# A change to a kernel

A Trainium2 kernel in raw Bass. Each change is traced through the code before it is run; then its result is given, and at the end why.

## The inputs

From the reference program:

~~~python
kernel_name = 'mk_seq_preln_d1_jaxref_r8_34a9e8'
~~~

The reference program's inputs, by name, type and shape:

~~~text
L0_attn_x: float32 [4, 1024, 128]
L0_attn_ln1_g: float32 [128]
L0_attn_ln1_b: float32 [128]
L0_attn_ln2_g: float32 [128]
L0_attn_ln2_b: float32 [128]
L0_attn_Wqkv: float32 [128, 384]
L0_attn_Wo: float32 [128, 128]
L0_attn_W1: float32 [128, 512]
L0_attn_b1: float32 [512]
L0_attn_W2: float32 [512, 128]
L0_attn_b2: float32 [128]
L0_ffn_Wq: float32 [128, 128]
L0_ffn_bq: float32 [128]
L0_ffn_Wk: float32 [128, 128]
L0_ffn_bk: float32 [128]
L0_ffn_Wv: float32 [128, 128]
L0_ffn_bv: float32 [128]
L0_ffn_Wo: float32 [128, 128]
L0_ffn_bo: float32 [128]
L0_ffn_Wg: float32 [128, 8]
L0_ffn_bg: float32 [8]
L0_ffn_W1: float32 [8, 128, 512]
L0_ffn_b1: float32 [8, 512]
L0_ffn_W2: float32 [8, 512, 128]
L0_ffn_b2: float32 [8, 128]
L0_ffn_g1: float32 [128]
L0_ffn_be1: float32 [128]
L0_ffn_g2: float32 [128]
L0_ffn_be2: float32 [128]
~~~

## The kernel

This version passes the check below. Parts that the changes do not touch are left out, as marked.

~~~python
from contextlib import ExitStack
import numpy as np
import concourse.bass as bass
from concourse import mybir
F32 = mybir.dt.float32
BF16 = mybir.dt.bfloat16
U32 = mybir.dt.uint32
I32 = mybir.dt.int32
ALU = mybir.AluOpType
ACT = mybir.ActivationFunctionType
AX = mybir.AxisListType
P = 128
B, S, D = 4, 1024, 128
# ... lines 14 to 16 left out
HG = 4
NG = B * H // HG
NQT = S // P
G = 512
GT = G // P
HALVES = S // G
# ... lines 23 to 26 left out
LOW = -3.0e38
# ... lines 28 to 45 left out
STAGE_TILES = ((0, ST), (0, TILES), (TILES, ST))
# ... lines 47 to 49 left out
KS = NS * DH
MAX_ROWS = 3
# ... lines 52 to 55 left out
M0, M1 = KS, KS + MAX_ROWS
MAX_COLS = MAX_ROWS * (HG // 2) * NQT
HALF = P // 2
PAIRS = HG // 2
PARTS = PAIRS
NRING = 9
RING = 2 * NRING
QB = 3
# ... lines 64 to 80 left out
def attention_plan(causal):
    chunks = []
    for qt in range(NQT):
        for kh in range(HALVES):
            width = min(G, (qt + 1) * P - kh * G) if causal else G
            if width <= 0:
                continue
            masked = causal and kh == qt // GT
            for pair in range(PAIRS):
                chunks.append((qt, pair, kh, width, masked))
    steps = []
    for qh in range(HALVES):
        n = (qh + 1) * GT if causal else NQT
        for kt in range(n):
            diagonal = causal and kt >= qh * GT
            steps.append((qh, kt, (kt - qh * GT) * P if diagonal else 0, diagonal, kt == 0, kt == n - 1))
    products = []
    for k, (_, _, c0, _, first, last) in enumerate(steps):
        parts = PARTS if G - c0 > G // PARTS else 1
        w = (G - c0) // parts
        for part in range(parts):
            products.append((PAIRS * k + (part if parts > 1 else PAIRS - 1), k, c0, part * w, w, first and part == 0,
                             last and part == parts - 1))
    n, units = len(chunks), PAIRS * len(steps)
    stream = [("chunk", 1, c) for c in range(LEAD, n)] + [("chunk", 2, c) for c in range(LEAD)]
    beside = {n - LEAD - 1: ("maxima", 1, 0), n - LEAD - 1 + COVER: ("transposes", 1, 0)}
    order, c = [], 0
    for u in range(units):
        order.append(("unit", 0, u))
        while c < (u + 1) * n // units:
            order.append(stream[c])
            if c in beside:
                order.append(beside[c])
            c += 1
        for v, product in enumerate(products):
            if (product[0] + BEHIND) % units == u:
                order.append(("values", -((product[0] + BEHIND) // units), v))
    return chunks, steps, products, order
def build(nc, t, out):
    with ExitStack() as ctx:
# ... lines 121 to 137 left out
        def tokens(dram_ap, b, half):
            return dram_ap[bass.ds(b * S + half * G, G), :].rearrange("(t p) d -> p t d", p=P)
# ... lines 140 to 142 left out
        later_keys = sb("later_keys", [P, 2, P], BF16)
# ... lines 144 to 164 left out
        later_all = sb("later_all", [P, P], BF16)
# ... lines 166 to 170 left out
        heads_in = sb("heads_in", [P, HG, G])
        heads_tok = sb("heads_tok", [P, GT, D])
        headsT = sb("headsT", [P, G])
        yT = sb("yT", [P, G])
        hT = sb("hT", [P, G])
# ... lines 176 to 179 left out
        parts = sb("parts", [P, 3, 2, G], BF16)
        v_all = sb("v_all", [P, NG * NQT * HG * DH])
        front = sb("front", [P, 4, G])
# ... lines 183 to 200 left out
        earlier = sb("earlier", [P, E, E])
# ... lines 202 to 220 left out
        k_work = sb("k_work", [P, QB, 2 * S], BF16)
        k_rows = [k_work[:, i, :].rearrange("p (l s) -> p l s", l=2) for i in range(QB)]
        q_work = sb("q_work", [P, QB, 2 * S], BF16)
        q_rows = [q_work[:, i, :].rearrange("p (l s) -> p l s", l=2) for i in range(QB)]
        xz = sb("xz", [P, GT, D])[:, :, :]
        xa = sb("xa", [P, GT, D])[:, :, :]
        v_ones = [sb(f"v_ones{i}", [P, NQT, HG, 32]) for i in range(QB)]
        probs = sb("probs", [P, NRING, 2, G])
# ... lines 229 to 233 left out
        first_offset = sb("first_offset", [P, 2, 2, GT])
# ... lines 235 to 245 left out
        row_max = sb("row_max", [P, 2, PAIRS, NQT, HALVES])
# ... lines 247 to 250 left out
        o_sums = sb("o_sums", [P, HALVES, G])
        banks03 = ctx.enter_context(nc.psum_tensor("banks03", [P, 4, G], F32))
        banks46 = ctx.enter_context(nc.psum_tensor("banks46", [P, EXP_BANKS, G], F32))
        bank = [banks03[:, i, :] for i in range(4)] + [banks46[:, i, :] for i in range(EXP_BANKS)]
        bank += [ctx.enter_context(nc.psum_tensor("bank7", [P, G], F32))[:, :]]
# ... lines 256 to 258 left out
        set_up = sem("set_up")
        loaded_rope = sem("loaded_rope")
        loaded_masks = sem("loaded_masks")
        ones_set = sem("ones_set")
# ... lines 263 to 270 left out
        class Project:
# ... lines 272 to 299 left out
            def rope(self, dve, n, half):
# ... lines 301 to 303 left out
                for i in range(4):
# ... lines 305 to 308 left out
                    table = rope[a][:, i % 2, half * G:(half + 1) * G]
                    if a == 1:
                        dve.tensor_tensor(to, src, table, ALU.mult).then_inc(s["products"], 1)
                    else:
                        dve.scalar_tensor_tensor(to, src, b_qk[:, i:i + 1], table, ALU.add, ALU.mult).then_inc(s["products"], 1)
            def rotate(self, dve, n):
# ... lines 315 to 318 left out
                dve.tensor_tensor(rot[:, :, :], t_cos[:, :, :], t_sin[:, :, :], ALU.add).then_inc(s["rot"], 1)
# ... lines 320 to 362 left out
            def store(self, sp, n, part):
# ... lines 364 to 366 left out
                for place in range(len(STORED)):
                    if STORED[place] == part:
                        d = dram[f"qk{a}"][place, :, b * HG:(b + 1) * HG, :, :, :].rearrange("i g r d (l s) -> (g r d l) i s", l=2)
                        sp.dma_start(d[:, :, half * G:(half + 1) * G], parts[:, part, :, :]).then_inc(self.stored[part], 16)
        proj = {a: Project(a) for a in (1, 2)}
        class Attention:
            def __init__(self, a):
                self.a = a
                self.causal = a == 1
                self.chunks, self.steps, self.products, self.order = attention_plan(self.causal)
                self.nc, self.ns = len(self.chunks), len(self.steps)
# ... lines 378 to 383 left out
                self.slots = [("chunk", 0, c) for c in range(LEAD)]
                for i in range(-1, NG):
                    for what, ahead, c in self.order:
                        if what == "chunk" and i + ahead < NG:
                            self.slots.append((what, i + ahead, c))
                        if what == "unit" and (i, c) in self.banked:
                            self.slots.append((*self.banked[i, c], 0))
                self.slot_of = {event: n for n, event in enumerate(self.slots)}
                self.ring = []
                for i in range(-1, NG):
                    for what, ahead, c in self.order:
                        if what == "unit" and i >= 0:
                            self.ring += [("exp", i * self.ne + 2 * c + par) for par in range(2)]
                            if (i, c) in self.turned:
                                q, k = self.turned[i, c]
                                self.ring.append(("turn", HALVES * q + k))
                        if what == "transposes" and i + ahead < NG:
                            self.ring.append(("max", i + ahead))
                self.ring_of = {event: n for n, event in enumerate(self.ring)}
                names = ("v_in", "chunk", "chunk_max", "maxima", "max_T", "max_out", "max_in",
                         "scores", "exps", "values", "sums")
                self.masked = [u for u in range(self.nu) if self.steps[u // PAIRS][3]]
                if self.causal:
                    names += ("blanked",)
                self.s = {x: sem(f"attend{a}_{x}") for x in names}
                self.rows_in = [sem(f"attend{a}_rows_in{i}") for i in range(QB)]
                self.out = [sem(f"attend{a}_out{i}") for i in range(HALVES)]
            def buf_of(self, what, g, c):
                return chunk_buf[self.slot_of[what, g, c] % CHUNK_BUFS]
# ... lines 413 to 416 left out
            def load(self, sp, i):
                buf = i % QB
                for part in range(MAX_ROWS):
                    sp.wait_ge(proj[self.a].stored[part], 16 * STORED.count(part) * (proj[self.a].base + HALVES * (i // HG + 1)))
                for i_qk, (tile, runs) in enumerate(((q_work, Q_RUNS), (k_work, K_RUNS))):
                    for par in range(2):
                        for slot, first, count in runs:
                            r = par * HALF + slot * DH
                            sp.dma_start(tile[r:r + count * DH, buf, :],
                                         dram[f"qk{self.a}"][first:first + count, i_qk, i, par, :, :]).then_inc(self.rows_in[buf], 16)
# ... lines 427 to 443 left out
            def sp_maxima(self, sp, i):
                sp.wait_ge(self.s["max_out"], i + 1)
                for par in range(2):
                    to = q_work[par * HALF + M0:par * HALF + M1, i % QB, :].rearrange("c (n s) -> c n s", s=P)
                    sp.dma_start(to, max_T[par * MAX_COLS:(par + 1) * MAX_COLS, :]).then_inc(self.s["max_in"], 16)
            def sp(self, sp, between=None, before=None):
                self.sp_maxima(sp, 0)
                for i in range(NG - 1):
# ... lines 452 to 454 left out
                    if i + QB < NG:
                        sp.wait_ge(self.s["scores"], (i + 1) * self.ne)
                        self.load(sp, i + QB)
# ... lines 458 to 463 left out
            def pe(self, pe, front=None, between=None, turn=None):
                s = self.s
                def free(slot):
                    if slot < CHUNK_BUFS:
                        return
                    what, g, c = self.slots[slot - CHUNK_BUFS]
                    if what == "chunk":
                        pe.wait_ge(s["chunk_max"], g * self.nc + c + 1)
                    elif what == "product":
                        pe.wait_ge(end["xc"], HALVES * (g + 1))
                    elif what == "turn":
                        pe.wait_ge(end["x1T"], HALVES * (g + 1))
                    elif what == "logits":
                        pe.wait_ge(end["gate"], HALVES * (g + 1))
                    else:
                        pe.wait_ge(end["slots"], g + 1)
                def ring_free(what, n):
                    x = self.ring_of[what, n]
                    if x < EXP_BANKS:
                        return
                    before, m = self.ring[x - EXP_BANKS]
                    if before == "exp":
                        pe.wait_ge(s["exps"], m + 1)
                    elif before == "max":
                        pe.wait_ge(s["max_out"], m + 1)
                    else:
                        pe.wait_ge(end["x1T"], m + 1)
                def chunk(g, c):
                    qt, pair, kh, width, masked = self.chunks[c]
                    q, k, to = q_rows[g % QB], k_rows[g % QB], self.buf_of("chunk", g, c)
                    if c == 0:
                        pe.wait_ge(self.rows_in[g % QB], 16 * ROW_LOADS * (g // QB + 1))
                    free(self.slot_of["chunk", g, c])
                    for par in range(2):
                        r = par * HALF
                        last = pe.matmul(to[:, par, 0:width], q[r:r + M0, pair, qt * P:(qt + 1) * P],
                                         k[r:r + M0, pair, kh * G:kh * G + width], start=True, stop=not masked)
                    if masked:
                        for half in range(2):
                            for par in range(2):
                                r, c0 = par * HALF, half * HALF
                                last = pe.matmul(to[:, par, width - P + c0:width], half_ident[r:r + HALF, half, :],
                                                 later_keys[r:r + HALF, half, c0:P], start=False, stop=half == 1)
                    last.then_inc(s["chunk"], 1)
                def maxima(g):
                    pe.wait_ge(s["maxima"], 5 * (g + 1))
                    ring_free("max", g)
                    pe.transpose(self.max_bank(g), max_parts[:, :, :, :].rearrange("p j c n -> p (j c n)"),
                                 ident_b[:, :]).then_inc(s["max_T"], 1)
                def unit(i, u):
                    qh, kt, c0, *_ = self.steps[u // PAIRS]
                    pair = u % PAIRS
                    q, k = q_rows[i % QB], k_rows[i % QB]
                    if u == 0:
                        pe.wait_ge(s["max_in"], 32 * (i + 1))
                    first = i * self.ne + 2 * u
                    to = [self.ring_bank("exp", first + par) for par in range(2)]
                    for par in range(2):
                        r = par * HALF
                        ring_free("exp", first + par)
                        pe.matmul(to[par][:, 0:G - c0], k[r:r + M1, pair, kt * P:(kt + 1) * P],
                                  q[r:r + M1, pair, qh * G + c0:(qh + 1) * G], start=True, stop=True).then_inc(s["scores"], 1)
                def values(i, v):
                    _, k, c0, c1, w, start, stop = self.products[v]
                    qh, kt, _, masked, *_ = self.steps[k]
                    e = i * self.ne + HG * k
                    pe.wait_ge(s["exps"], e + HG)
                    if masked:
                        pe.wait_ge(s["blanked"], i * len(self.masked) + self.masked.index(PAIRS * k + PAIRS - 1) + 1)
# ... lines 533 to 535 left out
                        pe.wait_ge(s["sums"], HALVES * i + qh)
                    for j in range(HG):
                        last = pe.matmul(bank[7][32 * j:32 * j + 32, c0 + c1:c0 + c1 + w],
                                         v_ones[i % QB][:, kt, j, :],
                                         prob_slots[:, (e + j) % RING, c1:c1 + w], start=start, stop=stop)
                    last.then_inc(s["values"], 1)
                for c in range(LEAD):
                    chunk(0, c)
                for i in range(-1, NG + 1):
                    for what, ahead, n in self.order:
                        if what == "unit" and 0 <= i < NG:
                            unit(i, n)
                            if (i, n) in self.banked:
                                free(self.slot_of[(*self.banked[i, n], 0)])
                                front(*self.banked[i, n])
                            if (i, n) in self.turned:
                                q, k = self.turned[i, n]
                                ring_free("turn", HALVES * q + k)
                                turn(q, k)
                            if between:
                                between(i, n)
                        if what == "values" and 0 <= i + ahead < NG:
                            values(i + ahead, n)
                        if what == "chunk" and i + ahead < NG:
                            chunk(i + ahead, n)
                        if what == "transposes" and i + ahead < NG:
                            maxima(i + ahead)
            def dve(self, dve, between=None):
                s = self.s
                def chunk(g, c):
                    qt, pair, kh, width, _ = self.chunks[c]
                    if c == 0 and g:
                        dve.wait_ge(s["maxima"], 5 * (g - 1) + 1)
                    dve.wait_ge(s["chunk"], g * self.nc + c + 1)
                    dve.tensor_reduce(row_max[:, :, pair, qt, kh], self.buf_of("chunk", g, c)[:, :, 0:width],
                                      AX.X, ALU.max).then_inc(s["chunk_max"], 1)
                def maxima(g):
                    dve.wait_ge(s["chunk_max"], (g + 1) * self.nc)
                    if g:
                        dve.wait_ge(s["maxima"], 5 * g)
                    dve.tensor_reduce(top_max[:, :, :], row_max[:, :, :, :, :].rearrange("p j l t h -> p j (l t) h"), AX.X,
                                      ALU.max).then_inc(s["maxima"], 1)
                dve.memset(row_max[:, :, :, :, :], LOW).then_inc(maxima_cleared, 1)
                dve.wait_ge(maxima_cleared, self.a)
                for c in range(LEAD):
                    chunk(0, c)
                for i in range(-1, NG):
                    for what, ahead, n in self.order:
                        if what == "unit" and i % HG == 1 and i > 1 and n == self.nu * 2 // 3:
                            self.reciprocals(dve, i // HG - 1)
                        if what == "unit" and i >= 0 and between:
                            between(i, n)
                        if what == "maxima" and i + ahead < NG:
                            maxima(i + ahead)
                        if what == "chunk" and i + ahead < NG:
                            chunk(i + ahead, n)
            def act(self, act, between=None):
                s = self.s
                def maxima(g):
                    act.wait_ge(s["max_T"], g + 1)
                    if g:
                        act.wait_ge(s["max_in"], 32 * g)
                    act.activation(max_T[:, :], self.max_bank(g), ACT.Copy).then_inc(s["max_out"], 1)
                def unit(i, u):
                    width = G - self.steps[u // PAIRS][2]
                    for e in (i * self.ne + 2 * u, i * self.ne + 2 * u + 1):
# ... lines 602 to 607 left out
                        act.activation(prob_slots[:, e % RING, 0:width], self.ring_bank("exp", e)[:, 0:width],
                                       ACT.Exp, scale=SCALE).then_inc(s["exps"], 1)
                def sums(i, u):
# ... lines 611 to 613 left out
                    (v, (unit, k, *_)), = lasts
# ... lines 615 to 631 left out
            def pool(self, pool, between=None):
                s = self.s
                def v_in(g):
                    if g >= QB:
                        pool.wait_ge(s["values"], (g - QB + 1) * self.nv)
                    pool.wait_ge(proj[self.a].s["v_kept"], proj[self.a].base + HALVES * (g // HG + 1))
                    src = v_all[:, bass.ts(g, NQT * HG * DH)].rearrange("p (k j d) -> p k j d", k=NQT, j=HG)
                    pool.tensor_copy(v_ones[g % QB][:, :, :, 0:DH], src).then_inc(s["v_in"], 1)
                def store(i, qh):
                    pool.wait_ge(s["sums"], HALVES * i + qh + 1)
                    d = dram[f"o{self.a}"][i:i + 1, :, qh * G:(qh + 1) * G].rearrange("o p s -> (o p) s")
# ... lines 643 to 655 left out
                def blank(i, u):
                    e = i * self.ne + 2 * u
                    pool.wait_ge(s["exps"], e + 2)
                    here = prob_slots[:, e % RING:e % RING + 2, 0:P]
                    pool.affine_select(here, here, [[0, 2], [1, P]], ALU.is_ge, 0.0, base=0,
# ... lines 661 to 663 left out
                for i in range(NG if self.causal else 0):
                    for u in range(self.nu):
                        if u == self.nu - LEAD and i + 1 < NG:
                            maxima(i + 1)
                        if u in self.masked:
# ... lines 669 to 718 left out
        LOAD_FROM = GROUPS - QB
# ... lines 720 to 751 left out
        y_rows = [x[:, i, :].bitcast(F32) for x in (k_work, q_work) for i in range(QB)]
        y_kept = [x[:, i * SIDES * D:(i + 1) * SIDES * D] for x in y_rows for i in range(4)]
        y_late = [x[:, :, :, :].rearrange("p a b c -> p (a b c)")[:, i * SIDES * D:(i + 1) * SIDES * D]
                  for x in v_ones for i in range(4)]
# ... lines 756 to 760 left out
        def front_bank(stage, q, k):
            if q < JOINED and stage == "turn":
                return attend[2].ring_bank("turn", HALVES * q + k)
            return bank[6 + k] if q == B - 1 else attend[2].buf_of(stage, q, 0)[:, k, :]
        def rank_bank(stage):
            return bank[6] if stage == STAGES - 1 else attend[2].buf_of("ranks", stage, 0)[:, 0, :]
        def hidden(m, f):
            return bank[2 * (m % 2) + f // 2][:, f % 2 * SIDES * P:(f % 2 + 1) * SIDES * P]
        def flat(tile):
            return tile.rearrange("p t d -> p (t d)")
        SCALE_AT, PRODUCT_AT, ADD_AT, ADD_LATE, APPLY_AT, TURN_AT = 4, 5, 5, 6, (7, 8), 8
        X1T_AT, LOGITS_AT, GATE_AT, X1_AT = 8, 9, 9, (10, 11)
        CHOOSE_AT, RANKS_AT, SORT_AT, SHARE_AT = 9, 10, 10, 12
        ROWS_FROM, ROWS_LATE = BLOCKS - 3, (2, 2, 1)
        LOAD_AT, COMBINE_AT, MOMENTS_LATE = (4, 8, 12, 16, 18, 21), (8, 13, 17, 22), (9, 14, 18)
        NORMAL_AT, FINISH_AT, OUT_AT = (13, 18, 22), (14, 19), (15, 20)
        ROWS_FROM, ROWS_LATE = BLOCKS - 3, (2, 2, 1)
        FOLD_UNIT, PRODUCT_FIRST, APPLY_FIRST, TURN_FIRST, INPUT_FIRST = 2, 8, 14, 17, 19
        block = ctx.enter_context(nc.Block())
        early, masks, late = [], [], []
        early += [(ident[:, :], t["ident"])]
        for i, x in enumerate(("ln1_g", "ln1_b", "ln2_g", "ln2_b")):
            early.append((cols1[:, i:i + 1], t[x].rearrange("(d o) -> d o", o=1)))
        early += [(w_qk[1][:, :, :], t["w_qk1"]), (w_v[1][:, :], t["w_v1"])]
        late += [(w_qk[2][:, :, :], t["w_qk2"]), (rope[2][:, :, :], t["rope2"]), (w_v[2][:, :], t["w_v2"])]
        for a in (1, 2):
            late.append((w_o[a][:, :], t[f"w_o{a}"]))
        for r in (0, HALF):
            for tile, x in ((half_ident, "ident_b"), (later_keys, "later_keys"), (later_keys_T, "later_keys_T")):
                masks.append((tile[r:r + HALF, :, :], t[x].rearrange("(h p) k -> p h k", h=2)))
        masks.append((ident_b[:, :], t["ident_b"]))
        late += [(iota_e[:, :], t["iota_e"]), (b_qk[:, :], t["b_qk"])]
        late.append((bv_col[:, :], t["bv"].rearrange("(d o) -> d o", o=1)))
        late.append((b2_rows[:, 0, :], t["b2"].rearrange("(o d) -> o d", o=1).broadcast_to([P, D])))
        late.append((bo_rows[:, 0, :], t["bo"].rearrange("(o d) -> o d", o=1).broadcast_to([P, D])))
        late.append((bg_rows[:, 0, :], t["bg"].rearrange("(o e) -> o e", o=1).broadcast_to([P, E])))
        late.append((later_all[:, :], t["later_keys"]))
        for i, x in enumerate(("g1", "be1")):
            late.append((cols2[:, i:i + 1], t[x].rearrange("(d o) -> d o", o=1)))
        for i, x in enumerate(("g1", "be1", "g2", "be2")):
            late.append((ln_rows[:, i, :], t[x].rearrange("(o d) -> o d", o=1).broadcast_to([P, D])))
        late += [(w1[:, :], t["w1"]), (b1c[:, :], t["b1c"]), (w2[:, :, :], t["w2"].rearrange("(f p) d -> p f d", p=P)),
                 (wg[:, :], t["wg"])]
        made = []
        for e in range(E):
            made.append((expert_d[e, :, 0:FF], t["ew1"][e, :, :]))
            made.append((expert_d[e, :, FF:2 * FF].rearrange("p (f d) -> p f d", f=FC),
                         t["ew2"][e, :, :].rearrange("(f p) d -> p f d", p=P)))
            made.append((expert_d[e, :, 2 * FF:2 * FF + FC], t["eb1c"][:, e, :]))
            made.append((expert_d[e, :, 2 * FF + FC:ROW], t["eb2"][e:e + 1, :].broadcast_to([P, D])))
        fills = []
        for i in range(SECTIONS):
            rows, n = xs_d[i].rearrange("(p r) d -> p r d", p=P), xs_d[i].shape[0] // P
            fills += [rows[:, r:min(r + FILL_RUN, n), :] for r in range(0, n, FILL_RUN)]
        FILLS = -(-len(fills) // (FRONT_GROUP[0] - 3))
        LATE_RUN, MADE_RUN = -(-len(late) // (NG - 2)), -(-len(made) // (NG - 4))
        def ready(eng):
            eng.wait_ge(loaded, 16 * len(early))
            eng.wait_ge(set_up, 1)
        def all_ready(eng):
            eng.wait_ge(loaded_masks, 16 * len(masks))
            eng.wait_ge(loaded_late, 16 * len(late))
        @block.sync
        def _(sp):
            def load_first(n):
                if n >= 3:
                    sp.wait_ge(first["ln"], n - 2)
# ... lines 828 to 834 left out
            for n in range(GROUPS):
# ... lines 836 to 840 left out
                if n >= LOAD_FROM:
                    if n == LOAD_FROM:
                        sp.wait_ge(ones_set, 2 * QB)
# ... lines 844 to 846 left out
                if n == 1:
                    for to, src in masks:
                        sp.dma_start(to, src).then_inc(loaded_masks, 16)
            def load_late(i):
                for to, src in late[LATE_RUN * i:LATE_RUN * (i + 1)]:
                    sp.dma_start(to, src).then_inc(loaded_late, 16)
            attend[1].sp(sp, between=load_late)
            def load_heads(n):
# ... lines 855 to 859 left out
                src = dram["o1"][b * HG:(b + 1) * HG, :, half * G:(half + 1) * G].rearrange("g (j r) s -> (g j) r s", r=32)
                sp.dma_start(m_heads[n % 2], src[:, 0:DH, :]).then_inc(heads_here[n % 2], 16)
                src = dram["rcp1"][b, :, half * G:(half + 1) * G].rearrange("h (o s) -> h o s", o=1).broadcast_to([H, DH, G])
# ... lines 863 to 898 left out
            def load_front(q, k):
# ... lines 900 to 910 left out
                src = dram["o2"][q * HG:(q + 1) * HG, :, k * G:(k + 1) * G].rearrange("g (j r) s -> (g j) r s", r=32)
                sp.dma_start(e_heads[k], src[:, 0:DH, :]).then_inc(end_heads[k], 16)
                src = dram["rcp2"][q, :, k * G:(k + 1) * G].rearrange("h (o s) -> h o s", o=1).broadcast_to([H, DH, G])
# ... lines 914 to 963 left out
            def load_after(i):
                for to, src in made[MADE_RUN * i:MADE_RUN * (i + 1)]:
                    sp.dma_start(to, src).then_inc(rows_made, 16)
                if i == 1:
                    sp.wait_ge(set_up, 2)
# ... lines 969 to 988 left out
                            n0 = BLOCKS + sum(ROWS_LATE[0:j - ROWS_FROM])
                            for n in range(n0, n0 + ROWS_LATE[j - ROWS_FROM]):
                                load_rows(n)
                    elif m + X_BUFS - 1 < SECTIONS * BLOCKS:
                        load_rows(m + X_BUFS - 1)
                    if m:
                        store_y(m - 1)
                    if section:
                        if j in OUT_AT:
                            store_out(*divmod(OUT_AT.index(j), HALVES))
                        if j in LOAD_AT:
                            load_x(*divmod(LOAD_AT.index(j), HALVES))
            store_y(SECTIONS * BLOCKS - 1)
            for n in range(len(OUT_AT), SETS):
                store_out(*divmod(n, HALVES))
            for n in range(len(LOAD_AT), SECTIONS * SETS):
                load_x(*divmod(n, HALVES))
            for n in range(SETS, SECTIONS * SETS):
                store_out(*divmod(n, HALVES))
            for h in range(SETS):
                sp.wait_ge(end_out[h], 16 * SECTIONS)
        @block.gpsimd
        def _(pool):
            pool.memset(e_base[:, :], float(np.exp(1.0)))
            pool.memset(ones_b[:, :], 1.0)
            for stage, (a, b) in enumerate(STAGE_TILES):
                pool.memset(picked[stage][:, b - a, :], 0.0)
            pool.memset(minus_halves[:, :, :], -0.5)
            pool.memset(minus_half[:, :], -0.5).then_inc(set_up, 1)
            pool.wait_ge(set_up, 1)
            for i in range(QB):
                pool.memset(k_work[HALF + 32:P, i, :], -1.0).then_inc(ones_set, 1)
            pool.wait_ge(ones_set, 2 * QB)
            def first_root(n):
                k = n % 2
                pool.wait_ge(first["moments"], 5 * n + 5)
                if n >= 2:
                    pool.wait_ge(first["ln"], n - 1)
                pool.tensor_tensor(first_rstd[:, k, :, :], first_var[:, k, :, :], minus_halves[:, :, :],
                                   ALU.pow).then_inc(first["offset"], 1)
                pool.wait_ge(first["offset"], 2 * n + 1)
                pool.tensor_tensor(first_offset[:, k, :, :], first_rstd[:, k, :, :],
                                   first_mean[:, k:k + 1, :].broadcast_to([P, 2, GT]), ALU.mult).then_inc(first["offset"], 1)
            first_root(0)
            first_root(1)
            for i in range(QB):
                pool.memset(v_ones[i][:, :, :, :], 1.0)
            for n in range(GROUPS):
                if n:
                    proj[1].low(pool, n - 1)
                if n + 2 < GROUPS:
                    first_root(n + 2)
            proj[1].low(pool, GROUPS - 1)
            def add_b2(n):
                pool.wait_ge(rows_here[n % 2], 32 * (n // 2 + 1))
                pool.tensor_tensor(m_x[n % 2], m_x[n % 2], b2_rows[:, :, :].broadcast_to([P, GT, D]),
                                   ALU.add).then_inc(mid["with_b2"], 1)
            def root(n, i, which, applied):
                pool.wait_ge(mid[f"moments_{which}"], 4 * n + 4)
                if n:
                    pool.wait_ge(mid[applied], n)
                pool.tensor_tensor(rstd[:, i, :], ve[:, i, :], minus_half[:, :], ALU.pow).then_inc(mid[f"offset_{which}"], 1)
                pool.wait_ge(mid[f"offset_{which}"], 2 * n + 1)
                pool.tensor_tensor(offset[:, i, :], rstd[:, i, :], minus_mean[:, i, :], ALU.mult).then_inc(mid[f"offset_{which}"], 1)
            def sum_x(n):
                pool.wait_ge(mid["with_b2"], n + 1)
                if n >= 2:
                    pool.wait_ge(mid["xf"], n - 1)
                pool.tensor_tensor(m_xcx[n % 2], m_xc, m_x[n % 2], ALU.add).then_inc(mid["xcx"], 1)
            def add_bo(n):
                pool.wait_ge(mid["z"], n + 1)
                pool.wait_ge(mid["folded"], 1)
                if n:
                    pool.wait_ge(mid["z_out"], 16 * n)
                pool.tensor_tensor(m_zo, xz, bo_rows[:, :, :].broadcast_to([P, GT, D]), ALU.add).then_inc(mid["zo"], 1)
            def add_be2(n):
                pool.wait_ge(mid["xf"], n + 1)
                if n:
                    pool.wait_ge(mid["x_out"], 16 * n)
                pool.tensor_tensor(xm, m_xf, ln_rows[:, 3:4, :].broadcast_to([P, GT, D]), ALU.add).then_inc(mid["xm"], 1)
            def first_x(i, point):
                if (i, point) == (NG - 1, 1):
                    all_ready(pool)
# ... lines 1072 to 1094 left out
            def first_x1(q, k):
# ... lines 1096 to 1100 left out
                pool.tensor_tensor(to, to, ln_rows[:, 1:2, :].broadcast_to([P, GT, D]), ALU.add).then_inc(end["x1"], 1)
# ... lines 1102 to 1109 left out
            def first_apply(q, k):
# ... lines 1111 to 1115 left out
                for g in range(GT):
                    last = pool.tensor_scalar(e_xd[k][:, g, :], e_xc[k][:, g, :], rstd[:, k, g:g + 1], offset[:, k, g:g + 1],
                                              ALU.mult, ALU.add)
# ... lines 1119 to 1125 left out
            def scatter(stage, first, last):
                a, _ = STAGE_TILES[stage]
# ... lines 1128 to 1167 left out
            def fronts(i, point):
                if (i, point) == (0, 0):
                    pool.wait_ge(mid["T"], GROUPS)
                    pool.memset(fill, 0.0).then_inc(set_up, 1)
# ... lines 1172 to 1208 left out
        def _(pe):
# ... lines 1210 to 1218 left out
            pe.wait_ge(loaded_masks, 16 * len(masks))
# ... lines 1220 to 1244 left out
            def first_x(i, u):
                if (i, u) == (NG - 1, FOLD_UNIT):
                    all_ready(pe)
                    pe.wait_ge(attend[1].s["chunk_max"], NG * attend[1].nc)
# ... lines 1249 to 1366 left out
                            ranks(STAGES - 1)
            down(SECTIONS * BLOCKS - 1)
        @block.vector
        def _(dve):
            def first_moments(n):
                k = n % 2
                dve.wait_ge(x_here[n % 3], 16 * (n // 3 + 1))
                for g in range(GT):
                    last = dve.bn_stats(stats[:, k, g, :], f_x[n % 3][:, g, :])
                last.then_inc(first["moments"], 1)
                dve.wait_ge(first["moments"], 5 * n + 1)
                for g in range(GT):
                    last = dve.bn_aggr(mv[:, k, g, :], stats[:, k, g, :])
                last.then_inc(first["moments"], 1)
                dve.wait_ge(first["moments"], 5 * n + 2)
                if n >= 2:
                    dve.wait_ge(first["offset"], 2 * n - 2)
                mean, var = mv[:, k, :, 0], mv[:, k, :, 1]
                dve.tensor_scalar(first_var[:, k, 0, :], var, 1.0 + EPS, EPS * EPS, ALU.mult, ALU.add).then_inc(first["moments"], 1)
                dve.tensor_scalar(first_var[:, k, 1, :], var, EPS, None, ALU.add).then_inc(first["moments"], 1)
                dve.tensor_scalar(first_mean[:, k, :], mean, -1.0, None, ALU.mult).then_inc(first["moments"], 1)
            first_moments(0)
            first_moments(1)
            dve.wait_ge(loaded_rope, 16)
            for n in range(GROUPS):
                proj[1].rope(dve, n, n % HALVES)
                proj[1].rotate(dve, n)
                if n + 2 < GROUPS:
                    first_moments(n + 2)
                proj[1].residual(dve, n)
            attend[1].dve(dve)
            all_ready(dve)
            def scale_heads(n):
                dve.wait_ge(heads_here[n % 2], 32 * (n // 2 + 1))
                if n:
                    dve.wait_ge(mid["product"], n)
                dve.tensor_tensor(headsT[:, :], m_heads[n % 2], m_rcp[n % 2], ALU.mult).then_inc(mid["heads"], 1)
            def moments(n, i, which, src):
                for g in range(GT):
                    last = dve.bn_stats(stats[:, i, g, :], src[:, g, :])
                last.then_inc(mid[f"moments_{which}"], 1)
                dve.wait_ge(mid[f"moments_{which}"], 4 * n + 1)
                for g in range(GT):
                    last = dve.bn_aggr(mv[:, i, g, :], stats[:, i, g, :])
                last.then_inc(mid[f"moments_{which}"], 1)
                dve.wait_ge(mid[f"moments_{which}"], 4 * n + 2)
                if n:
                    dve.wait_ge(mid[f"offset_{which}"], 2 * n)
                dve.tensor_scalar(ve[:, i, :], mv[:, i, :, 1], EPS, None, ALU.add).then_inc(mid[f"moments_{which}"], 1)
                dve.tensor_scalar(minus_mean[:, i, :], mv[:, i, :, 0], -1.0, None, ALU.mult).then_inc(mid[f"moments_{which}"], 1)
            def add_heads(n):
                dve.wait_ge(mid["product"], n + 1)
                dve.wait_ge(rows_here[n % 2], 32 * (n // 2 + 1))
                if n:
                    dve.wait_ge(mid["xcx"], n)
                    dve.wait_ge(mid["xd"], n)
                dve.tensor_tensor(flat(m_xc), bank[WO_BANK if n else 1], flat(m_ln[n % 2]), ALU.add).then_inc(mid["xc"], 1)
                dve.wait_ge(mid["xc"], n + 1)
                moments(n, 0, "x", m_xc)
            def add_down(n):
# ... lines 1427 to 1431 left out
                dve.tensor_tensor(flat(m_xf), bank[WO_BANK], flat(m_xcx[n % 2]), ALU.add).then_inc(mid["xf"], 1)
                dve.wait_ge(mid["xf"], n + 1)
                moments(n, 1, "z", m_xf)
            dve.tensor_scalar(before_b[:, :], later_all[:, :], 0.0, None, ALU.is_lt).then_inc(end["counted"], 1)
            scale_heads(0)
            dve.wait_ge(mid["fold"], 1)
            dve.tensor_tensor(bo_rows[:, 0, :], bank[V_BANK][:, 0:P], bo_rows[:, 0, :], ALU.add).then_inc(mid["folded"], 1)
# ... lines 1439 to 1458 left out
            dve.scalar_tensor_tensor(block_ids[:, :, :], this[:, 0:3, :], float(E), other[:, 0:3, :], ALU.mult, ALU.add)
# ... lines 1460 to 1465 left out
            def end_moments(n, k, src, at, kept, sems):
# ... lines 1467 to 1477 left out
                dve.tensor_scalar(v[:, k, :], mvs[:, k, :, 1], EPS, None, ALU.add).then_inc(end[sems + "moments"], 1)
                dve.tensor_scalar(m[:, k, :], mvs[:, k, :, 0], -1.0, None, ALU.mult).then_inc(end[sems + "moments"], 1)
            def end_add(q, k):
# ... lines 1481 to 1484 left out
                dve.tensor_tensor(flat(e_xc[k]), front_bank("product", q, k), flat(e_z[k]), ALU.add).then_inc(end["xc"], 1)
# ... lines 1486 to 1489 left out
            def first_apply(q, k):
# ... lines 1491 to 1494 left out
                for g in range(GT):
                    last = dve.tensor_scalar(e_xd[k][:, g, :], e_xc[k][:, g, :], rstd[:, k, g:g + 1], offset[:, k, g:g + 1],
                                             ALU.mult, ALU.add)
                last.then_inc(end["xd"], 1)
            def first_x1T(q, k):
# ... lines 1500 to 1502 left out
                dve.tensor_scalar(e_x1T[k], front_bank("turn", q, k), cols2[:, 0:1], cols2[:, 1:2], ALU.mult, ALU.add).then_inc(end["x1T"], 1)
            def end_x1(q, k):
# ... lines 1505 to 1511 left out
                dve.tensor_tensor(to, to, rows_of(1), ALU.add).then_inc(end["x1"], 1)
            def rows_of(i):
                return ln_rows[:, i:i + 1, :].broadcast_to([P, GT, D])
            def end_gate(q, k):
# ... lines 1516 to 1518 left out
                dve.tensor_tensor(gate[:, at:at + GT, :],
                                  front_bank("logits", q, k)[:, 0:GT * E].rearrange("p (t e) -> p t e", e=E),
                                  bg_rows[:, :, :].broadcast_to([P, GT, E]), ALU.add).then_inc(end["gate"], 1)
# ... lines 1522 to 1536 left out
            def choose(stage):
# ... lines 1538 to 1551 left out
                dve.tensor_tensor(picked[stage][:, 0:n, :], chosen[:, 0, a:b, :], chosen[:, 1, a:b, :], ALU.add).then_inc(end["picked"], 1)
            def share(section):
                dve.wait_ge(end["e2"], section + 1)
                w = pw[:, section, :, :]
                link(dve.tensor_scalar(esum[:, :], e2[:, :], 1.0, None, ALU.add))
                link(dve.reciprocal(w[:, 0, :], esum[:, :]))
                link(dve.tensor_tensor(w[:, 1, :], e2[:, :], w[:, 0, :], ALU.mult))
            def sort(stage):
# ... lines 1560 to 1570 left out
                link(dve.tensor_tensor(slot_te[:, a:b, :], within, base[:, :, :].broadcast_to([P, n, E]), ALU.add))
# ... lines 1572 to 1574 left out
                link(dve.tensor_reduce(slots_f[:, :, a:b], slot_pick[:, :, a:b, :], AX.X, ALU.add))
                if stage == STAGES - 1:
                    link(dve.tensor_tensor(total_of[:, :, 0], total, total_of[:, :, 0], ALU.add))
                if stage == 1:
                    link(dve.tensor_copy(total_of[:, :, 0], total))
                    link(dve.tensor_tensor(region_on[:, 0, :], region[:, 0, :], total_of[:, :, 0], ALU.add))
                dve.tensor_copy(slots[:, section, :, a:b], slots_f[:, :, a:b]).then_inc(end["slots"], 1)
            def list_blocks(section):
                link(dve.tensor_tensor(compared[:, :, :], total_of[:, :, :].broadcast_to([P, E, TILES]),
                                       full_blocks[:, :].rearrange("p (o t) -> p o t", o=1).broadcast_to([P, E, TILES]), ALU.is_gt))
                link(dve.tensor_reduce(blocks_of[:, 0, :], compared[:, :, :], AX.X, ALU.add))
                dve.tensor_scalar(skip_of[:, :, :], blocks_of[:, :, :], -1.0, float(CAP), ALU.mult, ALU.add)
                link(dve.tensor_tensor(earlier[:, :, :], blocks_of[:, :, :].broadcast_to([P, E, E]), before_e[:, :, :], ALU.mult))
                link(dve.tensor_reduce(start_of[:, 0, :], earlier[:, :, :], AX.X, ALU.add))
                link(dve.tensor_tensor(end_of[:, :, :], start_of[:, :, :], blocks_of[:, :, :], ALU.add))
# ... lines 1590 to 1592 left out
                link(dve.tensor_reduce(block_f[:, :], passed[:, :, 0:E - 1], AX.X, ALU.add))
                if section:
                    link(dve.tensor_tensor(skipped[:, :, :], passed[:, :, :], skip_of[:, :, :].broadcast_to([P, BLOCKS, E]), ALU.mult))
                    link(dve.tensor_reduce(row_f[:, :], skipped[:, :, :], AX.X, ALU.add))
                    link(dve.tensor_tensor(row_f[:, :], row_f[:, :], ids, ALU.add))
# ... lines 1598 to 1600 left out
            def place():
                link(dve.scalar_tensor_tensor(place_of[:, :, :], start_of[:, :, :], float(SIDES * P), region[:, :, :],
                                              ALU.mult, ALU.subtract))
                link(dve.tensor_tensor(slot_te[:, :, :], slot_te[:, :, :], place_of[:, :, :].broadcast_to([P, ST, E]), ALU.add))
# ... lines 1605 to 1607 left out
                link(dve.tensor_reduce(slots_f[:, :, :], slot_pick[:, :, :, :], AX.X, ALU.add))
# ... lines 1609 to 1614 left out
            def keep_y(m):
# ... lines 1616 to 1620 left out
                dve.tensor_tensor(y_of(m), bank[Y_BANK][:, 0:SIDES * D].rearrange("p (b d) -> p b d", b=SIDES), bias,
                                  ALU.add).then_inc(end["y"], 1)
            def combine(q, k):
# ... lines 1624 to 1631 left out
                for g in range(GT):
                    tile = k * GT + g
                    at = batch * TILES + tile
                    last = dve.scalar_tensor_tensor(e_sum[h][:, g, :], y_picked[:, h, 0, g, :], pw[:, section, 0, at:at + 1],
                                                    x1_rows[:, q * TILES + tile, :], ALU.mult, ALU.add)
                link(last)
                for g in range(GT):
                    at = batch * TILES + k * GT + g
                    dve.scalar_tensor_tensor(e_sum[h][:, g, :], y_picked[:, h, 1, g, :], pw[:, section, 1, at:at + 1],
                                             e_sum[h][:, g, :], ALU.mult, ALU.add).then_inc(end["sum"], 1)
# ... lines 1642 to 1645 left out
            def finish(q, k):
# ... lines 1647 to 1651 left out
                dve.tensor_tensor(flat(e_xm[h]), flat(e_sum[h]), flat(e_xm[h]), ALU.add).then_inc(finished[h], 1)
# ... lines 1653 to 1731 left out
            tail_moments(*divmod(SETS - 1, HALVES))
            for n in range(len(FINISH_AT), SETS):
                finish(*divmod(n, HALVES))
            for n in range(SETS, 2 * SETS):
                combine(*divmod(n, HALVES))
                tail_moments(*divmod(n, HALVES))
                if n >= SETS + 2:
                    finish(*divmod(n - 2, HALVES))
            for n in range(2 * SETS - 2, 2 * SETS):
                finish(*divmod(n, HALVES))
        @block.scalar
        def _(act):
            def first_z(n):
                k = n % 2
                act.wait_ge(first["offset"], 2 * n + 2)
                if n >= 2:
                    act.wait_ge(proj[1].s["zT"], n - 1)
                for g in range(GT):
                    last = act.activation(f_z[k][:, g, :], f_x[n % 3][:, g, :], ACT.Identity,
                                          scale=first_rstd[:, k, 0, g:g + 1], bias=first_offset[:, k, 0, g:g + 1])
                last.then_inc(first["z"], 1)
            def first_ln(n):
                k = n % 2
                if n >= 2:
                    act.wait_ge(ln_out[k], 16 * (n // 2))
                for g in range(GT):
                    last = act.activation(f_ln[k][:, g, :], f_x[n % 3][:, g, :], ACT.Identity,
                                          scale=first_rstd[:, k, 1, g:g + 1], bias=first_offset[:, k, 1, g:g + 1])
                last.then_inc(first["ln"], 1)
            act.wait_ge(set_up, 1)
            for i in range(QB):
                act.activation(k_work[32:HALF, i, :].rearrange("p (a s) -> p a s", s=P),
                               ones_b[32:HALF, :].rearrange("p (o s) -> p o s", o=1).broadcast_to([HALF - 32, 2 * S // P, P]),
                               ACT.Copy, scale=-1.0).then_inc(ones_set, 1)
            first_z(0)
            ready(act)
            proj[1].input(act, 0)
            first_z(1)
            first_ln(0)
            first_ln(1)
            for n in range(GROUPS):
                proj[1].keep(act, n)
                if n + 1 < GROUPS:
                    proj[1].input(act, n + 1)
                proj[1].high(act, n)
                proj[1].middle(act, n)
                if n + 2 < GROUPS:
                    first_z(n + 2)
                    first_ln(n + 2)
            act.wait_ge(proj[1].s["low"], GROUPS)
            for i in range(2):
                act.wait_ge(ln_out[i], 16 * GROUPS // 2)
            def apply_x(n):
                act.wait_ge(mid["offset_x"], 2 * n + 2)
                if n:
                    act.wait_ge(mid["T"], n)
                for g in range(GT):
                    last = act.activation(m_xd[:, g, :], m_xc[:, g, :], ACT.Identity, scale=rstd[:, 0, g:g + 1],
                                          bias=offset[:, 0, g:g + 1])
                last.then_inc(mid["xd"], 1)
            def apply_z(n):
                act.wait_ge(mid["offset_z"], 2 * n + 2)
                if n:
                    act.wait_ge(proj[2].s["zT"], GROUPS + n)
                    act.wait_ge(mid["z_out"], 16 * n)
                for g in range(GT):
                    last = act.activation(xz[:, g, :], m_xf[:, g, :], ACT.Identity, scale=rstd[:, 1, g:g + 1],
                                          bias=offset[:, 1, g:g + 1])
                last.then_inc(mid["z"], 1)
            def input_x(n):
                act.wait_ge(mid["T"], n + 1)
                if n:
                    act.wait_ge(mid["up"], FC * n)
                act.activation(yT[:, :], bank[T_BANK], ACT.Identity, scale=cols1[:, 2:3],
                               bias=cols1[:, 3:4]).then_inc(mid["yT"], 1)
            def first_x(i, u):
                if (i, u) == (NG - 1, APPLY_FIRST):
                    all_ready(act)
# ... lines 1810 to 1899 left out
def _columns(half_split):
    own, partner = [], []
    for r in range(P):
        hg, par, d, pair = r // 32, r % 32 // 16, r % 16 // 2, r % 2
        head = hg * HG + pair * 2 + par
        own.append(head * DH + d)
        partner.append(head * DH + ((d + DH // 2) % DH if half_split else d ^ 1))
    return own, partner
def kernel(**inputs):
# ... lines 1909 to 1913 left out
    later = np.where(heads[None, :] > heads[:, None], LOW, 0.0)
    arrays = {
        "x": a["attn_x"],
        "ident": np.eye(P, dtype=np.float32), "ident_b": np.eye(P).astype(bf),
        "later_keys": later.astype(bf), "later_keys_T": later.T.astype(bf),
# ... lines 1919 to 1946 left out
~~~

## The check

Each version is built for the chip and then run in the instruction-level simulator with its race detector on. The run must end, and the outputs must be finite and agree with the reference within bounds. A version can fail by a data race, a semaphore race, a deadlock, NaN or inf, wrong values, a read of memory that it has not written, or a refusal by the build. The simulator fills memory that was never written with NaN and refuses most reads of bytes that still belong to an earlier tile.

## Change 1, to the kernel above

~~~diff
--- before.py
+++ after.py
@@ -1016,9 +1016,9 @@
             pool.memset(minus_halves[:, :, :], -0.5)
             pool.memset(minus_half[:, :], -0.5).then_inc(set_up, 1)
             pool.wait_ge(set_up, 1)
-            for i in range(QB):
+            def ones(i):
                 pool.memset(k_work[HALF + 32:P, i, :], -1.0).then_inc(ones_set, 1)
-            pool.wait_ge(ones_set, 2 * QB)
+                pool.memset(v_ones[i][:, :, :, :], 1.0)
             def first_root(n):
                 k = n % 2
                 pool.wait_ge(first["moments"], 5 * n + 5)
@@ -1031,14 +1031,15 @@
                                    first_mean[:, k:k + 1, :].broadcast_to([P, 2, GT]), ALU.mult).then_inc(first["offset"], 1)
             first_root(0)
             first_root(1)
-            for i in range(QB):
-                pool.memset(v_ones[i][:, :, :, :], 1.0)
             for n in range(GROUPS):
                 if n:
                     proj[1].low(pool, n - 1)
                 if n + 2 < GROUPS:
                     first_root(n + 2)
+                if n < QB:
+                    ones(n)
             proj[1].low(pool, GROUPS - 1)
+            pool.wait_ge(ones_set, 2 * QB)
             def add_b2(n):
                 pool.wait_ge(rows_here[n % 2], 32 * (n // 2 + 1))
                 pool.tensor_tensor(m_x[n % 2], m_x[n % 2], b2_rows[:, :, :].broadcast_to([P, GT, D]),
@@ -1758,11 +1759,11 @@
                     last = act.activation(f_ln[k][:, g, :], f_x[n % 3][:, g, :], ACT.Identity,
                                           scale=first_rstd[:, k, 1, g:g + 1], bias=first_offset[:, k, 1, g:g + 1])
                 last.then_inc(first["ln"], 1)
-            act.wait_ge(set_up, 1)
-            for i in range(QB):
+            def ones(i):
                 act.activation(k_work[32:HALF, i, :].rearrange("p (a s) -> p a s", s=P),
                                ones_b[32:HALF, :].rearrange("p (o s) -> p o s", o=1).broadcast_to([HALF - 32, 2 * S // P, P]),
                                ACT.Copy, scale=-1.0).then_inc(ones_set, 1)
+            act.wait_ge(set_up, 1)
             first_z(0)
             ready(act)
             proj[1].input(act, 0)
@@ -1778,6 +1779,8 @@
                 if n + 2 < GROUPS:
                     first_z(n + 2)
                     first_ln(n + 2)
+                if n < QB:
+                    ones(n)
             act.wait_ge(proj[1].s["low"], GROUPS)
             for i in range(2):
                 act.wait_ge(ln_out[i], 16 * GROUPS // 2)
~~~

### Trace

1. The hunks in order.
- Pool, first hunk: the `k_work[HALF + 32:P, i, :]` memset loop becomes `ones(i)`, which also holds the `v_ones[i]` memset; `pool.wait_ge(ones_set, 2 * QB)` leaves the start.
- Pool, second hunk: the `v_ones` loop is removed; `ones(n)` is called for `n < QB` in the `GROUPS` loop; the `ones_set` wait is issued after `proj[1].low(pool, GROUPS - 1)`.
- Scalar, third hunk: the `k_work[32:HALF, i, :]` activation loop becomes `ones(i)`; `act.wait_ge(set_up, 1)` now stands before `first_z(0)`.
- Scalar, fourth hunk: `ones(n)` is called for `n < QB` in the `GROUPS` loop.

2. Count on `ones_set`. QB = 3. `GROUPS` is defined in left-out lines; the wait `HALVES * (i // HG + 1)` and `LOAD_FROM = GROUPS - QB` fit GROUPS = B × HALVES = 8, LOAD_FROM = 5. Trips n = 0, 1, 2 call `ones` on both engines, giving 3 + 3 = 6 increments. Trips 3 to 7 add none. Both printed waits ask for 6, the total, so no subset of increments meets them.

3. Can the later increments deadlock? The sync queue has `sp.wait_ge(ones_set, 2 * QB)` at n == 5. The sixth increment needs pool to pass `low(pool, 1)` and `first_root(4)`, and scalar to pass `middle(act, 2)`, `first_z(4)` and `first_ln(4)`. `first_root(4)` needs `first["moments"]` 25, hence `x_here[1]` at 32, the load of group 4. `first_ln(4)` needs `ln_out[0]` at 32, the stores of groups 0 and 2. Where the sync loop issues those loads and stores is left out. The printed waits concern groups 4 and below, and none of them names work placed after trip 5. The pool wait now comes later than before, which removes a stall.

4. Writes to `k_work` against the loads. `load` DMAs into `tile[r:r + count * DH, buf, :]`, with r = par × 64 + slot × DH, overlapping partitions 32..63 and 96..127. The sync wait for 6 at n == LOAD_FROM precedes the first load, so all six fills are complete. The matmuls wait on `rows_in`, which follows those DMAs. This chain is unchanged by the move.

5. `ones_b` read on scalar. It is written by `pool.memset(ones_b[:, :], 1.0)` before the memset that increments `set_up`. `act.wait_ge(set_up, 1)` is kept and precedes every `ones(n)`. Operands and shapes are those of the original instruction.

6. Readers and writers of `v_ones[i]`. The memset writes all 32 columns of `[P, NQT, HG, 32]`. Then `pool.tensor_copy(v_ones[g % QB][:, :, :, 0:DH], src).then_inc(s["v_in"], 1)` overwrites columns 0..DH−1, and `values` reads the tile on TensorE. Does anything order the memset's completion before the copy? The memset has no `then_inc`. The Trainium skill, GPSIMD Engine Reference, states that consecutive Pool instructions are no barrier between cores, and that each core serves its own 16 partitions; it also states that completion gates only what waits on the semaphore. So the order has to come from a later increment that pool waits on.

7. By hand. `v_ones[0]` is set in trip 0. It is followed by `first_root(3)`, whose first instruction increments `first["offset"]` and is awaited by `pool.wait_ge(first["offset"], 7)`. `v_ones[1]` in trip 1 is followed by the same pattern with value 9. `v_ones[2]` in trip 2 comes after the last `ones_set` increment, so the moved wait for 6 does not cover it. Trip 3 then runs `first_root(5)`: an increment and `pool.wait_ge(first["offset"], 11)`. Scalar's increments do not touch that semaphore, so 11 is reached only by that pool instruction, issued after the memset. All three memsets thus lie before a pool wait on a later pool instruction, and all before `v_in(0)`. Both writes cover the same 128 partitions, so each core handles its own rows in its queue order.

8. TensorE's read of columns DH..31. The wait in `values` that covers `v_in` is in left-out lines. The `v_in` increment is on the copy, which follows the waits of step 7.

9. Aliases. `y_rows` and `y_late` view `k_work` and `v_ones` in the expert stage, long after attention. Whether `f_x`, `f_z` or `f_ln` alias these tiles is not printed; the sync queue loads rows into `k_work` from trip 5 while the first loop still runs, which speaks against an alias there. No space is added.

10. Weighing. The count matches, the `k_work` fills are closed by the sync wait for 6, and no printed cycle appears. The riskiest new access is the memset of `v_ones[2]`, closed by `pool.wait_ge(first["offset"], 2 * n + 1)` in `first_root(5)`. The remaining risks are a deadlock through the unseen sync loop and an unseen alias. The forecast is a pass.

Verdict before the run: it passes the check (chance of passing: 85 in 100).

### Result

The version failed with a data race.

~~~text
RaceCondition: Serialization hazard (Pool instruction with Q7 core 6 writing SBUF partitions 96-111 then Pool instruction with Q7 core 0 writing SBUF partitions 96-111): the earlier instruction is Pool instruction #18 and engine Pool is only synchronized with Pool instructions through #17 when the current instruction issues; two Q7 cores both reading, or both writing, the same 16 SBUF partitions at the same time can corrupt data and hang the Pool engine (seen on trn2 hardware). Make the Pool engine wait for the earlier instruction's completion before it issues the current one.
Earlier instruction:
I-2274 :  PL TensorTensor wait:S[first_offset]>=5 out=[dt.float32@first_offset_set:[[16, 128], [1, 8]]] in=[dt.float32@first_rstd_set:[[16, 128], [1, 8]], dt.float32@first_mean_set:[[8, 128], [0, 2], [1, 4]]] op=AluOpType.mult  update:S[first_offset]++1
Current instruction:
I-2275 :  PL Memset out=[dt.bfloat16@k_work_set+589824:[[6144, 32], [1, 2048]]] mode=Const constant=49024  update:S[ones_set]++1
~~~

## Trying a fix

The message names core 6 of the multiply on `first_offset` and core 0 of the next `k_work` memset, both on partitions 96-111. Cores count from the operand's start: 0 for the multiply, `HALF + 32` = 96 for the memset. `first_root(2)` waits for 5, its multiply makes 6, and the moved `ones(0)` issues unwaited. The same slip follows: `v_ones[i]` starts at 0, so its cores 6 and 7 meet the memset's 0 and 1; the removed wait had parted them. A repair needs a wait or an explicit drain on each side. Before, `first["offset"]` at 2i + 6 serves. After, a count on `ones_set` can be filled by Scalar, unless Scalar waits for 2i + 1 before its own fill. Then Pool's wait for 2i + 1 proves its memset. No semaphore is free for another way.

~~~diff
--- before.py
+++ after.py
@@ -1018,5 +1018,7 @@
             pool.wait_ge(set_up, 1)
             def ones(i):
+                pool.wait_ge(first["offset"], 2 * i + 6)
                 pool.memset(k_work[HALF + 32:P, i, :], -1.0).then_inc(ones_set, 1)
+                pool.wait_ge(ones_set, 2 * i + 1)
                 pool.memset(v_ones[i][:, :, :, :], 1.0)
             def first_root(n):
@@ -1761,4 +1763,5 @@
                 last.then_inc(first["ln"], 1)
             def ones(i):
+                act.wait_ge(ones_set, 2 * i + 1)
                 act.activation(k_work[32:HALF, i, :].rearrange("p (a s) -> p a s", s=P),
                                ones_b[32:HALF, :].rearrange("p (o s) -> p o s", o=1).broadcast_to([HALF - 32, 2 * S // P, P]),
~~~

The increments of `ones_set` now alternate: Pool makes 1, 3 and 5, Scalar 2, 4 and 6, each ordered after the ones before it, so every count has one meaning and the total stays 6. Pool in trip i needs Scalar's fill of trip i - 1, and Scalar needs Pool's of trip i, which closes no printed cycle. Left-out waits in the sync loop or a left-out line of `low` remain the risk; a pass is likely. Chance of passing: 85 in 100.

The patched version passed the check.

The patched version passed and cures the fault; it was not run on a chip. Pool now waits on Scalar's earlier fill and Scalar on Pool's, which orders fills that touch different partitions. No run tested the wait before the `v_ones[i]` memset alone. "The increments of `ones_set` now alternate", each ordered after the ones before it, does not follow from the printed waits: none of them keeps Pool's second increment after Scalar's first. Each wait for 2i + 1 still proves Pool's memset of trip i, because Scalar's fill of that trip itself waits for 2i + 1. "No semaphore is free for another way" is shown by no printed line.

## Why change 1 failed

The rule comes from the message: two Q7 cores must not both read, or both write, the same 16 partitions at once, even in different tensors. Before the change, `pool.wait_ge(set_up, 1)` and `pool.wait_ge(ones_set, 2 * QB)` fenced the `k_work` memsets on both sides. On trn2 such meetings have been seen to corrupt data and hang the engine; whether two cores meet depends on timing.

The trace in hindsight. No step asked whether the Pool instruction before the moved `k_work[HALF + 32:P, i, :]` memset had completed; step 3 names `first_root(4)` only for the deadlock question. Step 4 tested the memset only against the loads. Step 6 cited the no-barrier warning but applied it to `v_ones` alone. Its "each core serves its own 16 partitions", taken as a fixed map, is false: core k handles partitions start + 16k to start + 16k + 15 of the operand. Step 10 called the memset of `v_ones[2]` the riskiest new access, which is false: the access that failed is the moved `k_work` memset.

Step 3 said that the later wait "removes a stall", but that is not all the wait did. Pool waited for its own three memsets, along with Scalar's three fills, although its next instruction never touches `k_work`.

The counts 6, 7, 9, 11, 25 and 32 hold on recount. Step 7 places the `v_ones[2]` memset "after the last `ones_set` increment", which holds only of Pool's own increments: Scalar's third may come later. The trace missed a second place as well: the `v_ones[i]` memset directly after the `k_work` memset. The patched version puts a wait there too; no run showed that hazard by itself.

To carry over. When a Pool instruction is moved, compare the start partitions of its operands with those of the Pool instructions before and after it. Where different cores would both read, or both write, the same 16 partitions, check that a completion wait separates the two instructions, whatever tensors they name. A wait by Pool on its own increments with no data dependence behind it may be that fence.
